# A change to a kernel

A Trainium2 kernel in Tile for eight cores. Each change is traced through the code before it is run; then its result is given, and at the end why.

## The inputs

From the reference program:

~~~python
kernel_name = 'mk_recurrent_d1_jaxref_r4_85f685'
_drawn_inputs = setup_float32
def setup_float32(seed: int=0):
    np.random.seed(seed)
    _w = jnp.asarray
    def _L0_attn_setup():
        import jax, jax.numpy as jnp
        import numpy as np
        B, S, D, H = (2, 512, 512, 16)
        HD = D // H
        NEG = jnp.float32(-1000000000.0)
        key = jax.random.key(0)
        ks = jax.random.split(key, 6)
        slopes = np.array([2 ** (-8.0 * (i + 1) / H) for i in range(H)], dtype=np.float32)
        return {'hidden_states': jax.random.normal(ks[0], (B, S, D), jnp.float32), 'qkv_w': jax.random.normal(ks[1], (3 * D, D), jnp.float32) * (1.0 / np.sqrt(D)), 'qkv_b': jax.random.normal(ks[2], (3 * D,), jnp.float32) * 0.01, 'out_w': jax.random.normal(ks[3], (D, D), jnp.float32) * (1.0 / np.sqrt(D)), 'out_b': jax.random.normal(ks[4], (D,), jnp.float32) * 0.01, 'alibi_slopes': jnp.asarray(slopes)}
    _L0_attn_in = _L0_attn_setup()
    def _L0_ffn_setup():
        import jax, jax.numpy as jnp
        import numpy as np
        B, S, H, E, K, I = (2, 256, 512, 32, 8, 192)
        key = jax.random.key(0)
        ks = jax.random.split(key, 5)
        scaled = lambda k, shp, fan: jax.random.normal(k, shp, jnp.float32) * fan ** (-0.5)
        return {'hidden_states': jax.random.normal(ks[0], (B, S, H), jnp.float32), 'router_w': scaled(ks[1], (E, H), H), 'w_gate': scaled(ks[2], (E, H, I), H), 'w_up': scaled(ks[3], (E, H, I), H), 'w_down': scaled(ks[4], (E, I, H), I)}
    _L0_ffn_in = _L0_ffn_setup()
    _d = {'L0_attn_hidden_states': _L0_attn_in['hidden_states'], 'L0_attn_qkv_w': _L0_attn_in['qkv_w'], 'L0_attn_qkv_b': _L0_attn_in['qkv_b'], 'L0_attn_out_w': _L0_attn_in['out_w'], 'L0_attn_out_b': _L0_attn_in['out_b'], 'L0_attn_alibi_slopes': _L0_attn_in['alibi_slopes'], 'L0_ffn_router_w': _L0_ffn_in['router_w'], 'L0_ffn_w_gate': _L0_ffn_in['w_gate'], 'L0_ffn_w_up': _L0_ffn_in['w_up'], 'L0_ffn_w_down': _L0_ffn_in['w_down']}
    _x0 = _d['L0_attn_hidden_states']
    _d['L0_attn_hidden_states'] = jax.random.normal(jax.random.fold_in(jax.random.key(0), 1), (2, 1024, 512), dtype=_x0.dtype)
    del _x0
    return _d
def setup_float32(seed=0):
    import zlib
    import numpy as np
    out = dict(_drawn_inputs(seed))
    spreads = {}
    factors = {'L0_attn_qkv_b': 40.9, 'L0_attn_out_b': 44.5}
    for name, (base, spread) in spreads.items():
        noise = np.random.default_rng([zlib.crc32(name.encode()), seed]).standard_normal(out[name].shape)
        drawn = base * np.exp(spread * noise) if base else spread * noise
        out[name] = jnp.asarray(drawn.astype(out[name].dtype))
    for name, factor in factors.items():
        out[name] = (out[name] * factor).astype(out[name].dtype)
    return out
def setup_inputs():
    return {k: jnp.asarray(v).astype(jnp.bfloat16) for k, v in setup_float32(0).items()}
~~~

## The kernel

This version passes the check below. Parts that the changes do not touch are left out, as marked.

~~~python
from contextlib import ExitStack
import ml_dtypes
import numpy as np
import concourse.bass as bass
import concourse.tile as tile
from concourse import mybir
from concourse.kernels.custom_comms.operand import DstId, remote_transfer
from concourse.libnrt import (
    TRN2_NUM_CORES_PER_NODE,
    PhysicalAddress,
    get_dma_mask_from_physical,
    logical_to_physical_core_id,
)
BF = mybir.dt.bfloat16
# ... lines 15 to 18 left out
GROUPS = [list(range(8))]
EPS = 1e-5
SCALE = float(1.0 / np.sqrt(32.0))
CAP = 56
SHIFT = 50.0
# ... lines 24 to 33 left out
ENG = 8
def gather0(tc, cc, recv, dst, src):
    for arm in tc.SwitchCoreId([mybir.EngineType.Pool], n=4 * TRN2_NUM_CORES_PER_NODE):
# ... lines 37 to 40 left out
        eng = [i for i in range(16) if mask >> i & 1][:ENG]
        cc.remote_dma_fused(
            [
                remote_transfer(
                    dst_ids=[DstId(rid=pa.rid, pnc=pa.pnc)],
                    dma_engine_mask=sum(1 << i for i in eng),
                    remote_sem=recv.sem,
                    src=src,
                    dst=dst[:, rank, :],
                )
            ]
        )
        if rank == 0:
            cc.wait_inc(recv, 8 * len(eng), acquire=[dst])
def kernel(tc, ins, outs):
    nc = tc.nc
    x = ins["L0_attn_hidden_states"]
    qkvw = ins["L0_attn_qkv_w"]
    qkvb = ins["L0_attn_qkv_b"]
    outw = ins["L0_attn_out_w"]
    outb = ins["L0_attn_out_b"]
    slopes = ins["L0_attn_alibi_slopes"]
    rtw = ins["L0_ffn_router_w"]
    wgd = ins["L0_ffn_w_gate"]
    wud = ins["L0_ffn_w_up"]
    wdd = ins["L0_ffn_w_down"]
    out = outs[0]
    pid = nc.partition_id()
    bat = pid // 4
    grp = pid % 4
    ident_t = nc.inline_tensor(_bf(np.eye(128)), name="ident_t")
    tri_t = nc.inline_tensor(_bf(np.triu(np.ones((128, 128)), 1)), name="tri_t")
    with ExitStack() as st:
        st.enter_context(nc.allow_non_contiguous_dma(reason="layouts"))
        const = st.enter_context(tc.tile_pool(name="const", bufs=1))
        work = st.enter_context(tc.tile_pool(name="work", bufs=2))
        ps = st.enter_context(tc.tile_pool(name="ps", bufs=2, space=bass.MemoryType.PSUM))
        midst = ExitStack()
        mid = midst.enter_context(tc.tile_pool(name="mid", bufs=1))
        attst = ExitStack()
        att = attst.enter_context(tc.tile_pool(name="att", bufs=1))
        def T(shape, dt, name):
            return const.tile(shape, dt, name=name)
        def M(shape, dt, name):
            return mid.tile(shape, dt, name=name)
        def A(shape, dt, name):
            return att.tile(shape, dt, name=name)
        def P(name, tag, dt=F32, shape=(128, 512)):
            return ps.tile(list(shape), dt, name=name, tag=tag)
        xr = M([128, 8, 512], BF, "xr")
        xb = x[bass.ds(bat, 1), :, :].rearrange("o (t p) d -> p (o t) d", p=128)
        for i in range(4):
            nc.sync.dma_start(out=xr[:, 2 * i : 2 * i + 2, :], in_=xb[:, 2 * i : 2 * i + 2, :])
        slb = T([128, 4], BF, "slb")
        nc.scalar.dma_start(out=slb[:], in_=slopes[:].rearrange("(o n) -> o n", o=1).to_broadcast([128, 4]))
        ident = T([128, 128], BF, "ident")
        nc.scalar.dma_start(out=ident[:], in_=ident_t[:, :])
        rwr = A([32, 512], BF, "rwr")
        nc.scalar.dma_start(out=rwr[:], in_=rtw[:, :])
        tri = T([128, 128], BF, "tri")
        nc.scalar.dma_start(out=tri[:], in_=tri_t[:, :])
        wraw = A([128, 3, 512], BF, "wraw")
        nc.sync.dma_start(
            out=wraw[:],
            in_=qkvw[:, :].rearrange("(j g r) d -> r g j d", j=3, g=4)[:, bass.ds(grp, 1), :, :].rearrange("r o j d -> r (o j) d"),
        )
        qkb = T([128, 3], BF, "qkb")
        nc.sync.dma_start(
            out=qkb[:],
            in_=qkvb[:].rearrange("(j g r) -> r g j", j=3, g=4)[:, bass.ds(grp, 1), :].rearrange("r o j -> r (o j)"),
        )
        wgu = M([128, 2, 8, 4, 192], BF, "wgu")
        wdA = M([128, 8, 512], BF, "wdA")
        wdB = M([128, 4, 512], BF, "wdB")
        for hf in range(2):
            es = slice(hf * 4, hf * 4 + 4)
            for j, src in ((0, wgd), (1, wud)):
                nc.sync.dma_start(
                    out=wgu[:, j, es, :, :].rearrange("p e c i -> p e (c i)"),
                    in_=src[es, :, :].rearrange("e (p c) i -> p e (c i)", c=4),
                )
            if hf == 0:
                nc.sync.dma_start(out=wdA[:], in_=wdd[:, 0:128, :].rearrange("e p n -> p e n"))
                for k in range(2):
                    nc.sync.dma_start(
                        out=wdB[64 * k : 64 * k + 64, :, :],
                        in_=wdd[:, 128:192, :].rearrange("(m k) p n -> k p m n", k=2)[k],
                    )
        owr = A([128, 4, 512], BF, "owr")
        nc.sync.dma_start(out=owr[:], in_=outw[:, :].rearrange("(n p) d -> p n d", p=128))
        obb = T([128, 512], BF, "obb")
# ... lines 132 to 219 stand in the diff
        sel = A([128, 8, 32], BF, "sel")
        selo = A([128, 8, 8], BF, "selo")
        pm = M([128, 8, 8], F32, "pm")
        pmb = A([128, 8, 8], BF, "pmb")
# ... lines 224 to 232 stand in the diff
                    nc.tensor.matmul(lg[:, tt, :], xnT[:, c, t * 128 : (t + 1) * 128], rwT[:, c, :], start=(c == 0), stop=(c == 3))
            nc.vector.tensor_copy(L[:, s4, :], lg[:])
# ... lines 235 to 279 stand in the diff
                io64[:].unsqueeze(1).to_broadcast([128, 8, 64]),
# ... lines 281 to 290 stand in the diff
                for e in range(8):
# ... lines 292 to 317 stand in the diff
            if p:
                th = work.tile([128, NS], BF, name="th")
                nc.scalar.activation(th[o, :], src[s_, :], AF.Tanh, scale=0.5)
                nc.vector.scalar_tensor_tensor(dst[o, :], th[o, :], 1.0, src[s_, :], op0=ALU.add, op1=ALU.mult)
            else:
                nc.scalar.activation(dst[o, :], src[s_, :], AF.Silu)
            return dst
        def gu(e, part, p, tag):
            ep, k = e // 2, e % 2
            pt = P("p" + part, tag, F32, (128, NS))
            for c in range(4):
# ... lines 329 to 337 stand in the diff
                    hold.pop(e)[:].rearrange("p (t s) -> p t s", t=8),
                    half,
                    pt[:].rearrange("p (t s) -> p t s", t=8),
                    op0=ALU.mult,
# ... lines 342 to 348 stand in the diff
                    half,
                    pt[64:128, :].rearrange("p (t s) -> p t s", t=8),
# ... lines 351 to 375 stand in the diff
                nc.tensor.matmul(
                    pss[:, i, 0:n],
                    kT[32 * h : 32 * h + 32, kb * 128 : kb * 128 + 128],
                    qT[32 * h : 32 * h + 32, q0 : q0 + n],
# ... lines 380 to 395 stand in the diff
            oac = oacs[qh]
            for i in range(2):
                h = hp * 2 + i
                for qb in range(off // 128, 4):
                    a = qb * 128 - off
                    nc.tensor.matmul(
                        oac[qb // 2][:, qb % 2, h, :],
                        pT[:, i, a : a + 128],
                        V[:, kb, h, :],
# ... lines 405 to 448 stand in the diff
        def down(ep, th):
            pds = [P("pd", "s", F32, (128, 2, 512)) for _ in range(2)]
            for i in range(2):
                tp = 2 * th + i
                for k in range(2):
                    e = 2 * ep + k
                    nc.tensor.matmul(
                        pds[i][:, k, :], hA[:, e, 2 * tp : 2 * tp + 2, :].rearrange("p t s -> p (t s)"), wdA[:, e, :], start=True, stop=False
                    )
            for i in range(2):
                tp = 2 * th + i
                for k in range(2):
                    ks = slice(64 * k, 64 * k + 64)
# ... lines 462 to 478 stand in the diff
            cs = slice(hf * 256, hf * 256 + 256)
            for tp in range(4):
                pc = P("pc", "s", F32, (128, 2, 512))
                for e in range(8):
                    for i in range(2):
                        ks = slice(64 * i, 64 * i + 64)
                        nc.tensor.matmul(pc[:, i, 0:256], SelT[ks, tp, e, :], y[ks, e, tp, cs], start=(e == 0), stop=(e == 7))
                if tp % 2:
                    nc.vector.tensor_copy(partv[:, hf, 2 * tp : 2 * tp + 2, :], pc[:, :, 0:256])
                else:
                    nc.scalar.copy(partv[:, hf, 2 * tp : 2 * tp + 2, :], pc[:, :, 0:256])
            with tc.collective(replica_groups=GROUPS, shared_outs=[pR[:, hf, :, :]], sems=1) as cc:
                (rs_,) = cc.sems
                inc = cc.remote_dma_broadcast_einops(
                    pR[:, hf, :, :], partv[:, hf, :, :], remote_sem=rs_, rearrange="R p S f -> S p R f"
                )
                cc.wait_inc(rs_, inc, acquire=[pR[:, hf, :, :]])
        sS = T([128, 2, 512], BF, "sS")
        for b in range(2):
            po = P("po", "o")
            for g in range(4):
                nc.tensor.matmul(po[:], oR[:, b * 4 + g, :], owT[:, g, :], start=(g == 0), stop=(g == 3))
            nc.vector.tensor_tensor(sS[:, b, :], po[:], obb[:], op=ALU.add)
        al = xg[:].rearrange("p c e t s -> p (c e t s)")[:, 0:8192].rearrange("p (h r f) -> p h r f", h=2, r=8)
        fin = T([128, 2, 512], BF, "fin")
        with tc.collective(replica_groups=GROUPS, shared_outs=[al], sems=2) as cc:
            for hf in range(2):
                cs = slice(hf * 256, hf * 256 + 256)
                pf = P("pf", "m", F32, (128, 2, 256))
                for b in range(2):
                    for g in range(4):
                        nc.tensor.matmul(pf[:, b, :], ident[:], pR[:, hf, b * 4 + g, :], start=(g == 0), stop=(g == 3))
                a = work.tile([128, 2, 256], BF, name="a")
                nc.scalar.activation(a[:], pf[:], AF.Silu)
                a2 = work.tile([128, 2, 256], BF, name="a2")
                nc.vector.tensor_tensor(a2[:], a[:], sS[:, :, cs], op=ALU.mult)
                fv = fin[:, hf, :].rearrange("p (b f) -> p b f", b=2)
                nc.vector.tensor_tensor(fv, a2[:], xres[:, :, cs], op=ALU.add)
                gather0(tc, cc, cc.sems[hf], al[:, hf], fin[:, hf, :])
                for b in range(2):
                    nc.sync.dma_start(
                        out=out[b, :, cs].rearrange("(t p) d -> p t d", p=128),
                        in_=al[:, hf][:, :, b * 256 : b * 256 + 256],
                    )
        midst.close()
~~~

## The check

Each version is built for the chip and then run in the instruction-level simulator with its race detector on. The run must end, and the outputs must be finite and agree with the reference within bounds. A version can fail by a data race, a semaphore race, a deadlock, NaN or inf, wrong values, a read of memory that it has not written, or a refusal by the build. The simulator fills memory that was never written with NaN and refuses most reads of bytes that still belong to an earlier tile. Tile gives a tile its slot at its first write; tiles of one tag take their slots in the order in which the code first writes them, while other ready work may be reordered; a deadlock over slots is found when the kernel is built.

## Change 1, to the kernel above

~~~diff
--- before.py
+++ after.py
@@ -132,88 +132,25 @@
         nc.sync.dma_start(out=obb[:], in_=outb[:].rearrange("(o n) -> o n", o=1).to_broadcast([128, 512]))
         xres = T([128, 2, 512], BF, "xres")
         nc.sync.dma_start(out=xres[:], in_=x[:, bass.ds(pid * 128, 128), :].rearrange("b p d -> p b d"))
-        mhalf = T([128, 2], F32, "mhalf")
-        nc.vector.memset(mhalf[:], -0.5)
+        mhalf = T([128, 8], F32, "mhalf")
         shf = T([128, 1], F32, "shf")
-        nc.vector.memset(shf[:], SHIFT)
         io64 = T([128, 64], BF, "io64")
-        nc.gpsimd.iota(io64[:], pattern=[[1, 64]], base=0, channel_multiplier=0, allow_small_or_imprecise_dtypes=True)
         rel = A([128, 1024], F32, "rel")
-        nc.gpsimd.iota(rel[:], pattern=[[-1, 1024]], base=0, channel_multiplier=1, allow_small_or_imprecise_dtypes=True)
-        nc.gpsimd.tensor_scalar(rel[:, 0:128], rel[:, 0:128], 0.0, None, op0=ALU.min)
         hA = M([128, 8, 8, 64], BF, "hA")
         hB = M([128, 4, 8, 64], BF, "hB")
         V = A([128, 8, 4, 33], BF, "V")
         slf = T([128, 4], F32, "slf")
-        nc.gpsimd.tensor_copy(slf[:], slb[:])
+        qbf = T([128, 3], F32, "qbf")
+        qbs = T([128, 1], F32, "qbs")
         D = A([128, 4, 1024], BF, "D")
-        for h in range(4):
-            nc.scalar.activation(D[:, h, :], rel[:], AF.Exp, scale=slf[:, h : h + 1])
-        nc.gpsimd.affine_select(
-            D[:, :, 0:128], D[:, :, 0:128], pattern=[[0, 4], [1, 128]], compare_op=ALU.is_ge, fill=0.0, base=0, channel_multiplier=-1
-        )
         xnA = xr
         xnT = M([128, 4, 1024], BF, "xnT")
+        wT = T([128, 4, 3, 128], BF, "wT")
+        rwT = T([128, 4, 32], BF, "rwT")
         mv = A([128, 8, 2], F32, "mv")
         ac = A([128, 4, 2], F32, "ac")
         rs = A([128, 8], F32, "rs")
         junk = A([128, 512], BF, "junk")
-        def stats_dve(t):
-            stt = work.tile([128, 6], F32, name="stt")
-            nc.vector.bn_stats(stt[:], xr[:, t, :])
-            nc.vector.bn_aggr(mv[:, t, :], stt[:])
-        def stats_act(t):
-            i = t - 4
-            nc.scalar.activation(junk[:], xr[:, t, :], AF.Copy, accum_out=ac[:, i, 0:1])
-            nc.scalar.activation(junk[:], xr[:, t, :], AF.Square, accum_out=ac[:, i, 1:2])
-            nc.vector.tensor_scalar(mv[:, t, 0:1], ac[:, i, 0:1], 1.0 / 512, None, op0=ALU.mult)
-            m2 = work.tile([128, 1], F32, name="m2")
-            nc.vector.tensor_tensor(m2[:], mv[:, t, 0:1], mv[:, t, 0:1], op=ALU.mult)
-            nc.vector.scalar_tensor_tensor(mv[:, t, 1:2], ac[:, i, 1:2], 1.0 / 512, m2[:], op0=ALU.mult, op1=ALU.subtract)
-        def norm(ts):
-            n = len(ts)
-            s_ = slice(ts[0], ts[0] + n)
-            ve = work.tile([128, 2], F32, name="ve")
-            nc.vector.tensor_scalar(ve[:, 0:n], mv[:, s_, 1], EPS, None, op0=ALU.add)
-            nc.gpsimd.tensor_tensor(rs[:, s_], ve[:, 0:n], mhalf[:, 0:n], op=ALU.pow)
-            for t in ts:
-                nc.vector.tensor_scalar(xnA[:, t, :], xr[:, t, :], mv[:, t, 0:1], rs[:, t : t + 1], op0=ALU.subtract, op1=ALU.mult)
-                pt = P("ptx", "mo"[t % 2], BF)
-                for c in range(4):
-                    nc.tensor.transpose(pt[:, c * 128 : (c + 1) * 128], xnA[:, t, :].rearrange("p (n c) -> p c n", c=4)[:, c, :], ident[:])
-                (nc.vector.tensor_copy if t % 2 else nc.scalar.copy)(
-                    xnT[:, :, t * 128 : (t + 1) * 128], pt[:].rearrange("p (c n) -> p c n", c=4)
-                )
-        for t in range(2):
-            stats_dve(t)
-        norm([0, 1])
-        for t in range(2, 4):
-            stats_dve(t)
-        norm([2, 3])
-        stats_act(5)
-        stats_act(7)
-        stats_dve(4)
-        norm([4, 5])
-        stats_dve(6)
-        norm([6, 7])
-        rwT = T([128, 4, 32], BF, "rwT")
-        pt = P("ptr", "s", BF, (128, 128))
-        for c in range(4):
-            nc.tensor.transpose(pt[:, c * 32 : (c + 1) * 32], rwr[:].rearrange("p (n c) -> p c n", c=4)[:, c, :], ident[0:32, 0:32])
-        nc.scalar.copy(rwT[:], pt[:].rearrange("p (c n) -> p c n", c=4))
-        wT = T([128, 4, 3, 128], BF, "wT")
-        for j in range(3):
-            pt = P("ptw", "s", BF)
-            for c in range(4):
-                nc.tensor.transpose(pt[:, c * 128 : (c + 1) * 128], wraw[:, j, :].rearrange("p (n c) -> p c n", c=4)[:, c, :], ident[:])
-            nc.scalar.copy(wT[:, :, j, :], pt[:].rearrange("p (c n) -> p c n", c=4))
-        qbf = T([128, 3], F32, "qbf")
-        nc.gpsimd.tensor_copy(qbf[:], qkb[:])
-        qbs = T([128, 1], F32, "qbs")
-        nc.gpsimd.tensor_scalar(qbs[:], qkb[:, 0:1], SCALE, None, op0=ALU.mult)
-        nc.gpsimd.memset(V[:, :, :, 32:33], 1.0)
-        nc.gpsimd.memset(hA[:, :, :, CAP:64], 0.0)
-        nc.gpsimd.memset(hB[:, :, :, CAP:64], 0.0)
         L = A([128, 8, 32], F32, "L")
         t8 = A([128, 8, 8], F32, "t8")
         Lr = A([128, 8, 32], F32, "Lr")
@@ -224,9 +161,53 @@
         Le = A([128, 8, 32], F32, "Le")
         sm = A([128, 8], F32, "sm")
         Wo = A([128, 8, 8], BF, "Wo")
-        def router(hf):
+        qT = A([128, 1024], BF, "qT")
+        kT = A([128, 1024], BF, "kT")
+        Sel = M([128, 8, 8, 64], BF, "Sel")
+        Selw = M([128, 8, 8, 64], BF, "Selw")
+        xg = M([128, 4, 8, 8, CAP], BF, "xg")
+        wx = M([128, 8, 4, 128], BF, "wx")
+        owT = T([128, 4, 512], BF, "owT")
+        oT = T([128, 8, 128], BF, "oT")
+        rl = T([128, 8, 4], F32, "rl")
+        SelT = xnT[:].rearrange("p a (b c) -> p a b c", b=8)
+        def stats_dve(t):
+            stt = work.tile([128, 6], F32, name="stt")
+            nc.vector.bn_stats(stt[:], xr[:, t, :])
+            nc.vector.bn_aggr(mv[:, t, :], stt[:])
+        def stats_act(t):
+            i = t - 4
+            nc.scalar.activation(junk[:], xr[:, t, :], AF.Copy, accum_out=ac[:, i, 0:1])
+            nc.scalar.activation(junk[:], xr[:, t, :], AF.Square, accum_out=ac[:, i, 1:2])
+        def stats_fix(t0, n):
+            s_ = slice(t0, t0 + n)
+            i_ = slice(t0 - 4, t0 - 4 + n)
+            nc.vector.tensor_scalar(mv[:, s_, 0], ac[:, i_, 0], 1.0 / 512, None, op0=ALU.mult)
+            m2 = work.tile([128, 4], F32, name="m2")
+            nc.vector.tensor_tensor(m2[:, 0:n], mv[:, s_, 0], mv[:, s_, 0], op=ALU.mult)
+            nc.vector.scalar_tensor_tensor(mv[:, s_, 1], ac[:, i_, 1], 1.0 / 512, m2[:, 0:n], op0=ALU.mult, op1=ALU.subtract)
+        def rstd(t0, n):
+            s_ = slice(t0, t0 + n)
+            ve = work.tile([128, 4], F32, name="ve")
+            nc.vector.tensor_scalar(ve[:, 0:n], mv[:, s_, 1], EPS, None, op0=ALU.add)
+            nc.gpsimd.tensor_tensor(rs[:, s_], ve[:, 0:n], mhalf[:, 0:n], op=ALU.pow)
+        def apply(t):
+            nc.vector.tensor_scalar(xnA[:, t, :], xr[:, t, :], mv[:, t, 0:1], rs[:, t : t + 1], op0=ALU.subtract, op1=ALU.mult)
+        def xpose(t, eng):
+            pt = P("ptx", "mo"[t % 2], BF)
+            for c in range(4):
+                nc.tensor.transpose(pt[:, c * 128 : (c + 1) * 128], xnA[:, t, :].rearrange("p (n c) -> p c n", c=4)[:, c, :], ident[:])
+            eng(xnT[:, :, t * 128 : (t + 1) * 128], pt[:].rearrange("p (c n) -> p c n", c=4))
+        def wpose(j, eng):
+            pt = P("ptw", "s", BF)
+            for c in range(4):
+                nc.tensor.transpose(pt[:, c * 128 : (c + 1) * 128], wraw[:, j, :].rearrange("p (n c) -> p c n", c=4)[:, c, :], ident[:])
+            eng(wT[:, :, j, :], pt[:].rearrange("p (c n) -> p c n", c=4))
+        def dtab(h):
+            nc.scalar.activation(D[:, h, :], rel[:], AF.Exp, scale=slf[:, h : h + 1])
+        def logits(hf):
             s4 = slice(hf * 4, hf * 4 + 4)
-            lg = P("lg", "m", F32, (128, 4, 32))
+            lg = P("lg", "s", F32, (128, 4, 32))
             for tt in range(4):
                 t = hf * 4 + tt
                 for c in range(4):
@@ -235,45 +216,29 @@
             for tt in range(4):
                 t = hf * 4 + tt
                 nc.vector.max(t8[:, t, :], L[:, t, :])
+            for tt in range(4):
+                t = hf * 4 + tt
                 nc.vector.match_replace(Lr[:, t, :], t8[:, t, :], L[:, t, :], -3e38)
             nc.vector.tensor_tensor(sel[:, s4, :], L[:, s4, :], Lr[:, s4, :], op=ALU.not_equal)
             nc.vector.tensor_copy(selo[:, s4, :], sel[:, s4, bass.ds(grp * 8, 8)])
+            nc.gpsimd.tensor_tensor(Le[:, s4, :], L[:, s4, :], t8[:, s4, 0:1].to_broadcast([128, 4, 32]), op=ALU.subtract)
+        def slots(hf):
+            s4 = slice(hf * 4, hf * 4 + 4)
             pp = P("pp", "o", F32, (128, 4, 8))
             nc.tensor.matmul(pp[:], tri[:], selo[:, s4, :], start=True, stop=True)
             nc.vector.scalar_tensor_tensor(pm[:, s4, :], pp[:], 1.0, selo[:, s4, :], op0=ALU.add, op1=ALU.mult)
             nc.vector.tensor_scalar(pmb[:, s4, :], pm[:, s4, :], -1.0, None, op0=ALU.add)
-            nc.gpsimd.tensor_tensor(Le[:, s4, :], L[:, s4, :], t8[:, s4, 0:1].to_broadcast([128, 4, 32]), op=ALU.subtract)
+        def wexp(hf):
+            s4 = slice(hf * 4, hf * 4 + 4)
             nc.scalar.activation(Le[:, s4, :], Le[:, s4, :], AF.Exp)
             nc.gpsimd.tensor_tensor(Le[:, s4, :], Le[:, s4, :], sel[:, s4, :], op=ALU.mult)
+        def wnorm(hf):
+            s4 = slice(hf * 4, hf * 4 + 4)
             nc.vector.tensor_reduce(sm[:, s4], Le[:, s4, :], axis=AX.X, op=ALU.add)
             nc.vector.reciprocal(sm[:, s4], sm[:, s4])
             nc.gpsimd.tensor_tensor(
                 Wo[:, s4, :], Le[:, s4, bass.ds(grp * 8, 8)], sm[:, s4].unsqueeze(2).to_broadcast([128, 4, 8]), op=ALU.mult
             )
-        qT = A([128, 1024], BF, "qT")
-        kT = A([128, 1024], BF, "kT")
-        def proj(hf):
-            cs = slice(hf * 512, hf * 512 + 512)
-            for j, dst in ((0, qT), (1, kT)):
-                pq = P("pq", "mo"[j])
-                for c in range(4):
-                    nc.tensor.matmul(pq[:], wT[:, c, j, :], xnT[:, c, cs], start=(c == 0), stop=(c == 3))
-                nc.scalar.activation(
-                    dst[:, cs], pq[:], AF.Identity, bias=(qbs[:] if j == 0 else qbf[:, 1:2]), scale=(SCALE if j == 0 else 1.0)
-                )
-            pv = P("pv", "mo"[hf], F32, (128, 4, 128))
-            for tt in range(4):
-                t = hf * 4 + tt
-                for c in range(4):
-                    nc.tensor.matmul(pv[:, tt, :], xnT[:, c, t * 128 : (t + 1) * 128], wT[:, c, 2, :], start=(c == 0), stop=(c == 3))
-            nc.scalar.copy(V[:, hf * 4 : hf * 4 + 4, :, 0:32], pv[:].rearrange("p t (h d) -> p t h d", h=4))
-        router(0)
-        proj(0)
-        router(1)
-        proj(1)
-        Sel = M([128, 8, 8, 64], BF, "Sel")
-        Selw = M([128, 8, 8, 64], BF, "Selw")
-        xg = M([128, 4, 8, 8, CAP], BF, "xg")
         def mksel(t):
             nc.vector.tensor_tensor(
                 Sel[:, t, :, :],
@@ -281,10 +246,24 @@
                 pmb[:, t, :].unsqueeze(2).to_broadcast([128, 8, 64]),
                 op=ALU.is_equal,
             )
+        def mkselw(t):
             nc.gpsimd.tensor_tensor(Selw[:, t, :, :], Sel[:, t, :, :], Wo[:, t, :].unsqueeze(2).to_broadcast([128, 8, 64]), op=ALU.mult)
+        def qk(j, hf):
+            cs = slice(hf * 512, hf * 512 + 512)
+            pq = P("pq", "mo"[j])
+            for c in range(4):
+                nc.tensor.matmul(pq[:], wT[:, c, j, :], xnT[:, c, cs], start=(c == 0), stop=(c == 3))
+            nc.scalar.activation(
+                (qT, kT)[j][:, cs], pq[:], AF.Identity, bias=(qbs[:] if j == 0 else qbf[:, 1:2]), scale=(SCALE if j == 0 else 1.0)
+            )
+        def vproj(hf, eng):
+            pv = P("pv", "mo"[hf], F32, (128, 4, 128))
+            for tt in range(4):
+                t = hf * 4 + tt
+                for c in range(4):
+                    nc.tensor.matmul(pv[:, tt, :], xnT[:, c, t * 128 : (t + 1) * 128], wT[:, c, 2, :], start=(c == 0), stop=(c == 3))
+            eng(V[:, hf * 4 : hf * 4 + 4, :, 0:32], pv[:].rearrange("p t (h d) -> p t h d", h=4))
         def dispatch(t, c2):
-            if c2 == 0:
-                mksel(t)
             pg = P("pgt", "m", BF, (128, 2, 8, CAP))
             for ci in range(2):
                 c = c2 * 2 + ci
@@ -292,26 +271,24 @@
                     nc.tensor.transpose(
                         pg[:, ci, e, :], xnA[:, t, :].rearrange("p (n c) -> p c n", c=4)[:, c, :], Sel[:, t, e, 0:CAP]
                     )
+            yield
             (nc.scalar.copy if c2 else nc.vector.tensor_copy)(xg[:, 2 * c2 : 2 * c2 + 2, :, t, :], pg[:])
-        SelT = xnT[:].rearrange("p a (b c) -> p a b c", b=8)
-        def selt(tp):
-            pt = P("pst", "m", BF, (128, 8, 128))
+        def selt(tp, tag):
+            pt = P("pst", tag, BF, (128, 8, 128))
             for e in range(8):
                 for i in range(2):
                     nc.tensor.transpose(pt[64 * i : 64 * i + 64, e, :], Selw[:, 2 * tp + i, e, :], ident[:])
-            if tp % 2:
-                nc.vector.tensor_copy(SelT[:, tp, :, :], pt[:])
-            else:
-                nc.scalar.copy(SelT[:, tp, :, :], pt[:])
-        owT = T([128, 4, 512], BF, "owT")
-        def mkow(n):
-            pt = P("pto", "m", BF)
+            yield
+            (nc.vector.tensor_copy if tp % 2 else nc.scalar.copy)(SelT[:, tp, :, :], pt[:])
+        def mkow(n, tag, eng):
+            pt = P("pto", tag, BF)
             for c in range(4):
                 nc.tensor.transpose(pt[:, c * 128 : (c + 1) * 128], owr[:, n, c * 128 : (c + 1) * 128], ident[:])
-            nc.vector.tensor_copy(owT[:, :, n * 128 : (n + 1) * 128], pt[:].rearrange("p (c n) -> p c n", c=4))
+            yield
+            eng(owT[:, :, n * 128 : (n + 1) * 128], pt[:].rearrange("p (c n) -> p c n", c=4))
         NS = 8 * CAP
         hold = {}
-        def gate(src, e, part, p, name):
+        def gate(src, part, p, name):
             dst = work.tile([128, NS], BF, name=name, bufs=3)
             o = slice(0, 128) if part == "g" else slice(64, 128)
             s_ = slice(0, 128) if part == "g" else slice(0, 64)
@@ -329,9 +306,10 @@
                 xe = xg[:, c, e, :, :].rearrange("p t s -> p (t s)")
                 w = {"g": wgu[:, 0, e, c, 0:128], "u": wgu[:, 1, e, c, 0:128], "x": wx[:, e, c, :]}[part]
                 nc.tensor.matmul(pt[:], w, xe, start=(c == 0), stop=(c == 3))
+            yield
             half = 0.5 if p else 1.0
             if part == "g":
-                hold[e] = gate(pt, e, "g", p, "sg")
+                hold[e] = gate(pt, "g", p, "sg")
             elif part == "u":
                 nc.vector.scalar_tensor_tensor(
                     hA[:, e, :, 0:CAP],
@@ -342,7 +320,7 @@
                     op1=ALU.mult,
                 )
             else:
-                sx = gate(pt, e, "x", p, "sx")
+                sx = gate(pt, "x", p, "sx")
                 nc.vector.scalar_tensor_tensor(
                     hB[64 * k : 64 * k + 64, ep, :, 0:CAP],
                     sx[64:128, :].rearrange("p (t s) -> p t s", t=8),
@@ -351,25 +329,14 @@
                     op0=ALU.mult,
                     op1=ALU.mult,
                 )
-        NE_T = 5
-        fills = [[(dispatch, (t, c2)) for c2 in range(2)] for t in range(8)]
-        fills += [[(gu, (e, p, True, "m"))] for e in range(NE_T) for p in "gux"]
-        rest = [(gu, (e, p, False)) for e in range(NE_T, 8) for p in "gux"]
-        oT = T([128, 8, 128], BF, "oT")
-        rl = T([128, 8, 4], F32, "rl")
-        wx = M([128, 8, 4, 128], BF, "wx")
-        for hf in range(2):
-            es = slice(hf * 4, hf * 4 + 4)
-            for j in range(2):
-                nc.gpsimd.tensor_copy(wx[:, es, :, 64 * j : 64 * j + 64], wgu[:, j, es, :, 128:192])
         oacs = {}
         pts = {}
+        def geom(qh, kb):
+            off = max(0, kb * 128 - qh * 512)
+            return off, 512 - off
         def scores(qh, kb, hp):
-            off = max(0, kb * 128 - qh * 512)
-            n = 512 - off
+            off, n = geom(qh, kb)
             q0 = qh * 512 + off
-            pT = att.tile([128, 2, 512], BF, name="pT", bufs=6)
-            pts[qh, kb, hp] = pT
             pss = P("pss", "s", F32, (128, 2, 512))
             for i in range(2):
                 h = hp * 2 + i
@@ -380,16 +347,19 @@
                     start=True,
                     stop=True,
                 )
+            return pss
+        def expo(s, pss):
+            n = geom(s[0], s[1])[1]
+            pT = att.tile([128, 2, 512], BF, name="pT", bufs=6)
+            pts[s] = pT
             nc.scalar.activation(pT[:, :, 0:n], pss[:, :, 0:n], AF.Exp, bias=shf[:])
         def weigh(qh, kb, hp):
-            off = max(0, kb * 128 - qh * 512)
-            n = 512 - off
+            off, n = geom(qh, kb)
             j0 = qh * 512 + off - kb * 128
             pT = pts[qh, kb, hp]
-            hs2 = slice(hp * 2, hp * 2 + 2)
-            nc.vector.tensor_tensor(pT[:, :, 0:n], pT[:, :, 0:n], D[:, hs2, j0 : j0 + n], op=ALU.mult)
+            nc.vector.tensor_tensor(pT[:, :, 0:n], pT[:, :, 0:n], D[:, hp * 2 : hp * 2 + 2, j0 : j0 + n], op=ALU.mult)
         def pv_(qh, kb, hp):
-            off = max(0, kb * 128 - qh * 512)
+            off, n = geom(qh, kb)
             pT = pts.pop((qh, kb, hp))
             if kb == 0 and hp == 0:
                 oacs[qh] = [P("oac", "o", F32, (128, 2, 4, 33)) for _ in range(2)]
@@ -405,44 +375,150 @@
                         start=(kb == 0 and h == 0 and qb % 2 == 0),
                         stop=(h == 3 and qb % 2 == 1 and kb == qh * 4 + qb),
                     )
-        def finish(qh):
-            oac = oacs[qh]
+        ons = {}
+        def onorm(qh):
+            oac = oacs.pop(qh)
             for i in range(2):
                 qs = slice(qh * 4 + 2 * i, qh * 4 + 2 * i + 2)
                 nc.vector.reciprocal(rl[:, qs, :], oac[i][:, :, :, 32])
-                on = work.tile([128, 2, 4, 32], BF, name="on")
+                on = work.tile([128, 2, 4, 32], BF, name="on", bufs=4)
+                ons[qh, i] = on
                 nc.vector.tensor_tensor(
                     on[:], oac[i][:, :, :, 0:32], rl[:, qs, :].unsqueeze(3).to_broadcast([128, 2, 4, 32]), op=ALU.mult
                 )
-                po = P("pot", "m", BF, (128, 2, 128))
-                for k in range(2):
-                    nc.tensor.transpose(po[:, k, :], on[:, k, :, :].rearrange("p h d -> p (h d)"), ident[:])
-                nc.scalar.activation(oT[:, qs, :], po[:], AF.Identity, bias=qbf[:, 2:3])
+        def ounit(qh, i, tag):
+            qs = slice(qh * 4 + 2 * i, qh * 4 + 2 * i + 2)
+            po = P("pot", tag, BF, (128, 2, 128))
+            for k in range(2):
+                nc.tensor.transpose(po[:, k, :], ons[qh, i][:, k, :, :].rearrange("p h d -> p (h d)"), ident[:])
+            yield
+            nc.scalar.activation(oT[:, qs, :], po[:], AF.Identity, bias=qbf[:, 2:3])
+        def fin_gen(g):
+            for _ in g:
+                pass
+        V_, S_ = nc.vector.tensor_copy, nc.scalar.copy
+        ENGS = {mybir.EngineType.PE, mybir.EngineType.Activation, mybir.EngineType.DVE}
+        with tc.manual_schedule(engines=ENGS | {mybir.EngineType.Pool}):
+            nc.vector.memset(mhalf[:], -0.5)
+            nc.vector.memset(shf[:], SHIFT)
+            nc.gpsimd.iota(rel[:], pattern=[[-1, 1024]], base=0, channel_multiplier=1, allow_small_or_imprecise_dtypes=True)
+            nc.vector.tensor_copy(slf[:], slb[:])
+            nc.vector.tensor_scalar(rel[:, 0:128], rel[:, 0:128], 0.0, None, op0=ALU.min)
+            pt = P("ptr", "s", BF, (128, 128))
+            for c in range(4):
+                nc.tensor.transpose(pt[:, c * 32 : (c + 1) * 32], rwr[:].rearrange("p (n c) -> p c n", c=4)[:, c, :], ident[0:32, 0:32])
+            nc.scalar.copy(rwT[:], pt[:].rearrange("p (c n) -> p c n", c=4))
+            dtab(0)
+            dtab(1)
+            stats_dve(0)
+            stats_dve(1)
+            rstd(0, 2)
+            stats_dve(2)
+            stats_dve(3)
+            rstd(2, 2)
+            stats_act(5)
+            stats_act(6)
+            apply(0)
+            apply(1)
+            xpose(0, S_)
+            xpose(1, S_)
+            stats_dve(4)
+            stats_fix(5, 2)
+            rstd(4, 3)
+            apply(2)
+            apply(3)
+            stats_act(7)
+            xpose(2, V_)
+            xpose(3, S_)
+            apply(4)
+            apply(5)
+            apply(6)
+            stats_fix(7, 1)
+            rstd(7, 1)
+            xpose(4, V_)
+            xpose(5, S_)
+            apply(7)
+            for j in range(2):
+                wpose(j, S_)
+            xpose(6, V_)
+            xpose(7, S_)
+            wpose(2, V_)
+            nc.gpsimd.tensor_copy(qbf[:], qkb[:])
+            nc.gpsimd.tensor_scalar(qbs[:], qkb[:, 0:1], SCALE, None, op0=ALU.mult)
+            nc.gpsimd.iota(io64[:], pattern=[[1, 64]], base=0, channel_multiplier=0, allow_small_or_imprecise_dtypes=True)
+            nc.gpsimd.affine_select(
+                D[:, 0:2, 0:128], D[:, 0:2, 0:128], pattern=[[0, 2], [1, 128]], compare_op=ALU.is_ge, fill=0.0, base=0, channel_multiplier=-1
+            )
+            nc.gpsimd.memset(V[:, :, :, 32:33], 1.0)
+            logits(0)
+            logits(1)
+            qk(0, 0)
+            slots(0)
+            qk(1, 0)
+            wexp(0)
+            slots(1)
+            mksel(0)
+            dtab(2)
+            wnorm(0)
+            mksel(1)
+            vproj(0, S_)
+            wexp(1)
+            dtab(3)
+            nc.gpsimd.affine_select(
+                D[:, 2:4, 0:128], D[:, 2:4, 0:128], pattern=[[0, 2], [1, 128]], compare_op=ALU.is_ge, fill=0.0, base=0, channel_multiplier=-1
+            )
+            wnorm(1)
+            mkselw(0)
+            mkselw(1)
+            nc.gpsimd.memset(hA[:, :, :, CAP:64], 0.0)
+            nc.gpsimd.memset(hB[:, :, :, CAP:64], 0.0)
+        NE_T = 5
         steps = [(qh, kb, hp) for qh in range(2) for kb in range(4 * (qh + 1)) for hp in range(2)]
+        fills = [[dispatch(t, c2) for c2 in range(2)] for t in range(8)]
+        fills += [[gu(e, p, True, "m")] for e in range(NE_T) for p in "gux"]
         LAG = 2
-        for i, s in enumerate(steps + [None] * LAG):
-            if s is not None:
-                scores(*s)
-                weigh(*s)
-            if i >= LAG:
-                d = steps[i - LAG]
-                pv_(*d)
-                if d == (0, 3, 1):
-                    finish(0)
-            if fills:
-                for f, a in fills.pop(0):
-                    f(*a)
-        finish(1)
-        assert not fills
-        for n in range(4):
-            mkow(n)
-        for tp in range(4):
-            selt(tp)
-        oR = T([128, 8, 128], BF, "oR")
-        with tc.collective(replica_groups=GROUPS, shared_outs=[oR[:]], sems=1) as cc:
-            (rs_,) = cc.sems
-            inc = cc.remote_dma_broadcast_einops(oR[:], oT[:], remote_sem=rs_, rearrange="R p S f -> S p R f")
-            cc.wait_inc(rs_, inc, acquire=[oR[:]])
+        wxs = [(j, hf) for hf in range(2) for j in range(2)]
+        with tc.manual_schedule(engines=ENGS):
+            pend = []
+            extra = {1: [lambda: qk(0, 1)], 2: [lambda: qk(1, 1)], 3: [lambda: vproj(1, S_)]}
+            for i in range(len(steps) + LAG):
+                s = steps[i] if i < len(steps) else None
+                pss = scores(*s) if s else None
+                if i < 6:
+                    mksel(i + 2)
+                    mkselw(i + 2)
+                if i >= LAG:
+                    d = steps[i - LAG]
+                    pv_(*d)
+                cur = fills.pop(0) if fills else []
+                for g in cur:
+                    next(g)
+                if i >= LAG:
+                    if d == (0, 3, 1):
+                        onorm(0)
+                if s and i >= 1:
+                    weigh(*steps[i - 1])
+                elif 0 <= i - 1 < len(steps):
+                    weigh(*steps[i - 1])
+                for g in pend:
+                    fin_gen(g)
+                if s:
+                    expo(s, pss)
+                for f in extra.get(i, []):
+                    f()
+                if wxs and i >= 4:
+                    j, hf = wxs.pop(0)
+                    es = slice(hf * 4, hf * 4 + 4)
+                    nc.gpsimd.tensor_copy(wx[:, es, :, 64 * j : 64 * j + 64], wgu[:, j, es, :, 128:192])
+                pend = cur
+            for g in pend:
+                fin_gen(g)
+            rest = list(fills)
+            for u in rest:
+                for g in u:
+                    next(g)
+                    fin_gen(g)
+            onorm(1)
         attst.close()
         ypool = midst.enter_context(tc.tile_pool(name="ypool", bufs=1))
         y = ypool.tile([128, 8, 4, 512], BF, name="y")
@@ -462,17 +538,29 @@
                     nc.tensor.matmul(
                         pds[i][:, k, :], hB[ks, ep, 2 * tp : 2 * tp + 2, :].rearrange("p t s -> p (t s)"), wdB[ks, ep, :], start=False, stop=True
                     )
+            yield
             nc.vector.tensor_copy(y[:, 2 * ep : 2 * ep + 2, 2 * th, :], pds[0][:])
             nc.scalar.copy(y[:, 2 * ep : 2 * ep + 2, 2 * th + 1, :], pds[1][:])
-        downs = [(ep, th) for ep in range(4) for th in range(2)]
-        for i, (f, a) in enumerate(rest):
-            f(*a, "mo"[i % 2])
-            if i % 3 == 1:
-                down(*downs.pop(0))
-            if i % 3 == 2 and len(downs) > 4:
-                down(*downs.pop(0))
-        while downs:
-            down(*downs.pop(0))
+        with tc.manual_schedule(engines=ENGS):
+            G = lambda e, p, t: gu(e, p, False, t)
+            units = [
+                G(5, "g", "m"), ounit(0, 0, "o"), ounit(0, 1, "o"), G(5, "u", "m"), ounit(1, 0, "o"), ounit(1, 1, "o"),
+                G(5, "x", "m"), mkow(0, "o", V_), mkow(1, "o", S_), down(0, 0), G(6, "g", "m"), mkow(2, "o", V_), mkow(3, "o", S_), down(0, 1),
+                G(6, "u", "m"), down(1, 0), G(6, "x", "o"), down(1, 1), G(7, "g", "m"), down(2, 0), G(7, "u", "o"), down(2, 1),
+                G(7, "x", "m"), selt(0, "o"), selt(1, "o"), down(3, 0), selt(2, "m"), selt(3, "o"), down(3, 1),
+            ]
+            pend = None
+            for u in units:
+                next(u)
+                if pend:
+                    fin_gen(pend)
+                pend = u
+            fin_gen(pend)
+        oR = T([128, 8, 128], BF, "oR")
+        with tc.collective(replica_groups=GROUPS, shared_outs=[oR[:]], sems=1) as cc:
+            (rs_,) = cc.sems
+            inc = cc.remote_dma_broadcast_einops(oR[:], oT[:], remote_sem=rs_, rearrange="R p S f -> S p R f")
+            cc.wait_inc(rs_, inc, acquire=[oR[:]])
         partv = xr[:].rearrange("p t d -> p (t d)").rearrange("p (h s f) -> p h s f", h=2, s=8)
         pR = T([128, 2, 8, 256], BF, "pR")
         for hf in range(2):
~~~

### Trace

1. The hunks, in order.
 - Hunk 1: `mhalf` widens to [128, 8]. The memsets, iotas, D table, statistics, norm and weight transposes leave their old places. New declarations are hoisted (`qT`, `kT`, `Sel`, `Selw`, `xg`, `wx`, `owT`, `oT`, `rl`). Helpers `stats_fix`, `rstd`, `apply`, `xpose`, `wpose`, `dtab` appear.
 - Hunks 2 and 3: `router` splits into `logits`, `slots`, `wexp`, `wnorm`; `lg` moves from tag "m" to "s". `proj` splits into `qk` (tags "mo"[j]) and `vproj` (tags "mo"[hf]).
 - Hunks 4 to 6: `mkselw` splits off `mksel`. `dispatch`, `selt`, `mkow` and `gu` become generators with a yield between the PE work and the evacuation.
 - Hunks 7 and 8: `scores`, `expo`, `weigh` and `pv_` are separated.
 - Hunk 9: `finish` becomes `onorm` plus `ounit`. Two `manual_schedule` blocks hold the prologue and the attention loop; `extra` places `qk(0, 1)`, `qk(1, 1)` and `vproj(1, S_)` inside the loop.
 - Hunk 10: `down` becomes a generator. A third manual block runs `units`; the `oR` exchange moves after it.

2. PSUM capacity. Tag "s" has its largest tile at (128, 2, 512) F32, 4096 bytes, so 2 banks times `bufs=2` makes 4. Tag "m" tops out at 2048 bytes: 1 bank times 2. Tag "o" likewise takes 2. The total is 8 banks, the number the Trainium skill gives per partition. It fits, with exactly two slots for "o" and two for "m".

3. Prologue order. Does a vector read precede its writer? `rel` is written by the Pool iota, then clamped by `nc.vector.tensor_scalar(rel[:, 0:128]...`, then read by `dtab(0)`. `mhalf` is memset before `rstd(0, 2)`, and n reaches 3, inside its 8 columns. `qbf`, `qbs` and `io64` are traced before `qk(0, 0)` and `mksel(0)`. The V ones column and `D[:, 0:2]` masking are traced before the loop; `D[:, 2:4]` is masked after `dtab(3)`. All writers come first in the trace, so these reads close.

4. Statistics indices. `stats_act(5)` and `(6)` fill `ac` rows 1 and 2; `stats_fix(5, 2)` reads `slice(1, 3)`. `stats_act(7)` fills row 3; `stats_fix(7, 1)` reads `slice(3, 4)`. `rstd(4, 3)` covers 4 to 6, with `mv[4]` coming from `stats_dve(4)`. The indices agree.

5. Prologue slots. The "m"/"o" tiles are the `ptx` pairs, then `pq`, `pp`, `pq`, `pp`, `pv`. Each is evacuated by an instruction traced before any third allocation of that tag needs its slot: `xpose(0)` and `xpose(2)` on "m" are copied by ACT and DVE at once. `slots(0)` on "o" is read by DVE directly after its matmul. Nothing here waits on later PE work.

6. Fill counts. `steps` has 8 + 16 = 24 entries; `fills` has 8 + 15 = 23. The loop runs 26 trips, so `fills` is empty at i = 23 and `rest` is empty. No unit is lost.

7. Tag "m" in the loop. At i = 1 `next(g)` writes `dispatch(1, 0)` and `(1, 1)` before the copies of `dispatch(0, *)` are traced. Does PE block for ever? The DVE copy sits behind `weigh(steps[0])`, which needs only `expo` of trip 0, and the ACT copy sits behind that `expo`. They can run while PE waits, so both slots free. Then `qk(0, 1)` takes "m" at i = 1. It needs `dispatch(1, 0)` copied by DVE at i = 2, behind `mksel(4)` and `weigh(steps[1])`; the latter needs `expo` of trip 1, which ACT issues ahead of the `qk` activation. The chain ends, so this one is not a cycle.

8. Tag "o" in the loop. At i = 2, `d = steps[0] = (0, 0, 0)`. `pv_` meets `if kb == 0 and hp == 0:` and makes `oacs[qh] = [P("oac", "o", ...) for _ in range(2)]`. With off = 0, qb runs 0 to 3, so `oac[qb // 2]` writes both tiles. Both "o" slots are now held.
 When are they released? The last accessor of each is `onorm(0)`, called on `d == (0, 3, 1)`, which is steps[7], at i = 9.

9. Is "o" asked for between i = 2 and i = 9? `extra` has `2: [lambda: qk(1, 1)]`. In `qk`, `pq = P("pq", "mo"[j])` with j = 1 gives tag "o". It is traced at the end of trip 2, after `pv_` of the same trip. Its first matmul into `pq` needs an "o" slot, and both belong to `oac`. At i = 3, `vproj(1, S_)` asks for "mo"[1], again "o".

10. Can PE go past that matmul? The loop is in `tc.manual_schedule(engines=ENGS)` and ENGS contains PE, Activation and DVE. The name and the hand-interleaved order indicate that these queues keep the written order; the construct's definition is not printed. PE then stands at `qk(1, 1)` of trip 2. The `oac` release needs `pv_` for steps[1] to steps[7], traced at i = 3 to 9 on the same PE queue, behind the blocked matmul. The Trainium skill says that MATMULs start in program order on TensorE, so the queue itself does not hop over.
 ACT closes a second loop: the `pq` activation precedes `expo` of trip 3, which later `pv_` steps need.

11. Could "o" have been freed otherwise? `onorm` is the sole reader of `oac`, and `oacs.pop` is only there. Tiles of one tag take slots in first-write order, and `oac` writes precede `pq`. The earlier code ran `proj(1)` ahead of the loop, so this wait is new.

12. The remaining places, briefly. `ounit`, `mkow`, `selt` and `down` in `units` alternate "m", "o" and "s" with one pending unit. `on` has `bufs=4` for four tiles held until `units`. `owr` (A) is read by `mkow` and `Selw` by `selt` after `attst.close()`; `Selw` is in `mid`, while `owr` is in the closed `att` pool, where the new `y` pool may take space. That would be a later trouble, if any.

13. Weighing. The `owr` read after close is possible, and comes later. The slot cycle is certain under the written PE order: `qk(1, 1)` waits for an "o" slot that `onorm(0)` can free only after `pv_` steps queued behind it. The forecast is a deadlock, found at build. What could spare this slot cycle is a schedule that reorders both PE and ACT inside the manual block.

Verdict before the run: it deadlocks (chance of passing: 4 in 100).

### Result

The version deadlocked.

~~~text
concourse.bass_interp.DeadlockException: Deadlock detected!
Tile pq_584 (needed by I-585, InstMatmult from kernel.py::255) is waiting for a slot of tag 'o' of pool 'ps' (bufs=2); all of that tag's slots are held by oac_535, oac_536.
If the tiles on a line above must be live at the same time, raise bufs= for their tag or give some of them another tag.
Core 0, ins I-586, InstMatmult from kernel.py::255 deadlocked waiting for instruction I-585, InstMatmult from kernel.py::255 to start in instruction I-586
Core 0, ins I-587, InstMatmult from kernel.py::255 deadlocked waiting for instruction I-586, InstMatmult from kernel.py::255 to start in instruction I-587
Core 0, ins I-589, InstActivation from kernel.py::256 deadlocked waiting for instruction I-588, InstMatmult from kernel.py::255 to complete in instruction I-589
Core 0, ins I-591, InstMatmult from kernel.py::343 deadlocked waiting for instruction I-588, InstMatmult from kernel.py::255 to start in instruction I-591
Core 0, ins I-592, InstMatmult from kernel.py::343 deadlocked waiting for instruction I-591, InstMatmult from kernel.py::343 to start in instruction I-592
Core 0, ins I-595, InstMatmult from kernel.py::371 deadlocked waiting for instruction I-592, InstMatmult from kernel.py::343 to start in instruction I-595
Core 0, ins I-596, InstMatmult from kernel.py::371 deadlocked waiting for instruction I-595, InstMatmult from kernel.py::371 to start in instruction I-596
Core 0, ins I-597, InstMatmult from kernel.py::371 deadlocked waiting for instruction I-596, InstMatmult from kernel.py::371 to start in instruction I-597
Core 0, ins I-598, InstMatmult from kernel.py::371 deadlocked waiting for instruction I-597, InstMatmult from kernels/tile
~~~

## Why change 1 failed

Another version passed the same check. Against the failing version:

~~~diff
--- before.py
+++ after.py
@@ -474,13 +474,13 @@
             nc.gpsimd.memset(hB[:, :, :, CAP:64], 0.0)
         NE_T = 5
         steps = [(qh, kb, hp) for qh in range(2) for kb in range(4 * (qh + 1)) for hp in range(2)]
-        fills = [[dispatch(t, c2) for c2 in range(2)] for t in range(8)]
+        fills = [[], []] + [[dispatch(t, c2) for c2 in range(2)] for t in range(8)]
         fills += [[gu(e, p, True, "m")] for e in range(NE_T) for p in "gux"]
         LAG = 2
         wxs = [(j, hf) for hf in range(2) for j in range(2)]
         with tc.manual_schedule(engines=ENGS):
             pend = []
-            extra = {1: [lambda: qk(0, 1)], 2: [lambda: qk(1, 1)], 3: [lambda: vproj(1, S_)]}
+            extra = {0: [lambda: qk(0, 1), lambda: qk(1, 1)], 1: [lambda: vproj(1, S_)]}
             for i in range(len(steps) + LAG):
                 s = steps[i] if i < len(steps) else None
                 pss = scores(*s) if s else None
@@ -491,6 +491,10 @@
                     d = steps[i - LAG]
                     pv_(*d)
                 cur = fills.pop(0) if fills else []
+                if i == 10:
+                    for g in pend:
+                        fin_gen(g)
+                    pend = []
                 for g in cur:
                     next(g)
                 if i >= LAG:
~~~

The rule in play is in the message: `pq_584` needs a slot of tag 'o' with `bufs=2`, and both slots are "held by oac_535, oac_536". At trip 2 `d = steps[0]`, so `pv_` creates both `oac` tiles through `P("oac", "o", ...)`. Their only reader is `onorm(0)`, reached at `d == (0, 3, 1)`, which is steps[7], at trip 9. But `2: [lambda: qk(1, 1)]` runs at the end of trip 2 and asks for `"mo"[1]`, an 'o' slot.

The message shows PE keeping the written order: I-586 and I-587 wait behind I-585, I-591 behind I-588, and I-595 onward, likely the next `pv_` matmuls, behind I-592. Those `pv_` matmuls must run before `onorm(0)` can free a slot. ACT is stuck as well, since I-589 waits for I-588. `vproj(1, S_)` at trip 3 would have asked for 'o' next.

The repair's `extra = {0: [lambda: qk(0, 1), lambda: qk(1, 1)], 1: [lambda: vproj(1, S_)]}` puts both 'o' requests ahead of trip 2, each evacuated by ACT code written before the `oac` tiles. That removes the cycle itself. The leading `[[], []]` keeps `dispatch` tiles off tag "m" in trips 0 and 1, where `qk(0, 1)` now takes one.

On a chip. The build stops while the instructions are being ordered, so no program exists and nothing reaches a chip.

The trace in hindsight. The forecast was right. Steps 8 to 10 decided it. Step 10 guessed that `manual_schedule` keeps PE order; the message's chain settles that.

Step 1 is false: "Hunk 1" holds the hoisted `qT` and the helpers, but they stand in the second hunk; "Hunk 9: `finish` becomes `onorm`" is the tenth, and "Hunk 10: `down`" the eleventh. Likewise `qk` and `vproj` are added in the fourth hunk, not in the second or third, and `expo`, `weigh` and `pv_` stand in the ninth, not in the seventh or eighth.

The trace missed a second fault, likely and not run: at trip 8 `next(g)` of `gu(0, "g", ...)` reads `xg` for every t, while the `dispatch(7, ...)` copies are written only afterwards, in the `pend` loop. The repair's `if i == 10:` flush puts them first.

The `owr` doubt of step 12 stands unchanged in the passing version, and the check did not object.

To carry over. When code that takes a tile of a shared PSUM tag is moved into a hand-ordered loop, list which tiles of that tag are held at that trip, and check that their last reader does not depend on later work of the queue that would block.
